# A change to a kernel

A Trainium2 kernel in Tile for eight cores. Each change is traced through the code before it is run; then its result is given, and at the end why.

## The reference

~~~python
import numpy as np
import jax
import jax.numpy as jnp
def _softmax(x, axis=-1):
    return jax.nn.softmax(x, axis=axis)
def _gelu(x):
    return jax.nn.gelu(x, approximate=True)
def _silu(x):
    return jax.nn.silu(x)
def _sigmoid(x):
    return jax.nn.sigmoid(x)
def _layernorm(x, axis=-1, eps=1e-05):
    m = jnp.mean(x, axis=axis, keepdims=True)
    v = jnp.var(x, axis=axis, keepdims=True)
    return (x - m) / jnp.sqrt(v + eps)
def _scatter_add(tgt, idx, src, axis=0):
    return tgt.at[idx].add(src)
def _segment_sum(src, seg, n):
    return jax.ops.segment_sum(src, seg, n)
kernel_name = 'mk_seq_postln_d1_jaxref_r8_3904c6'
def setup_float32(seed: int=0):
    np.random.seed(seed)
    _w = jnp.asarray
    def _L0_attn_setup():
        import jax, jax.numpy as jnp
        import numpy as np
        D_MODEL, N_HEADS, BATCH, SEQ = (128, 16, 2, 256)
        def get_freqs(seq, n_dim):
            inv_freq = 1.0 / 10000.0 ** (jnp.arange(0, n_dim, 2, dtype=jnp.float32) / n_dim)
            pos = jnp.arange(seq, dtype=jnp.float32)
            return pos[:, None] * inv_freq[None, :]
        def rope(x, freq):
            cos = jnp.cos(freq)[None, :, None, :]
            sin = jnp.sin(freq)[None, :, None, :]
            x1, x2 = (x[..., ::2], x[..., 1::2])
            r1 = x1 * cos - x2 * sin
            r2 = x1 * sin + x2 * cos
            return jnp.stack([r1, r2], axis=-1).reshape(x.shape)
        key = jax.random.key(0)
        ks = jax.random.split(key, 5)
        w_scale = 0.01
        return {'x': jax.random.normal(ks[0], (BATCH, SEQ, D_MODEL), dtype=jnp.float32), 'qw': jax.random.normal(ks[1], (D_MODEL, D_MODEL), dtype=jnp.float32) * w_scale, 'kw': jax.random.normal(ks[2], (D_MODEL, D_MODEL), dtype=jnp.float32) * w_scale, 'vw': jax.random.normal(ks[3], (D_MODEL, D_MODEL), dtype=jnp.float32) * w_scale, 'ow': jax.random.normal(ks[4], (D_MODEL, D_MODEL), dtype=jnp.float32) * w_scale}
    _L0_attn_in = _L0_attn_setup()
    def _L0_ffn_setup():
        import jax, jax.numpy as jnp
        import numpy as np
        B, S, D, F, E, K = (4, 256, 128, 512, 4, 2)
        key = jax.random.key(0)
        k = jax.random.split(key, 6)
        x = jax.random.normal(k[0], (B, S, D), jnp.float32)
        router_w = jax.random.normal(k[1], (D, E), jnp.float32) * D ** (-0.5)
        router_b = jnp.zeros((E,), jnp.float32)
        w1 = jax.random.normal(k[2], (E, D, F), jnp.float32) * 0.02
        w3 = jax.random.normal(k[3], (E, D, F), jnp.float32) * 0.02
        w2 = jax.random.normal(k[4], (E, F, D), jnp.float32) * 0.02
        return {'x': x, 'router_w': router_w, 'router_b': router_b, 'w1': w1, 'w3': w3, 'w2': w2}
    _L0_ffn_in = _L0_ffn_setup()
    _d = {'L0_attn_x': _L0_attn_in['x'], 'L0_attn_qw': _L0_attn_in['qw'], 'L0_attn_kw': _L0_attn_in['kw'], 'L0_attn_vw': _L0_attn_in['vw'], 'L0_attn_ow': _L0_attn_in['ow'], 'L0_ffn_router_w': _L0_ffn_in['router_w'], 'L0_ffn_router_b': _L0_ffn_in['router_b'], 'L0_ffn_w1': _L0_ffn_in['w1'], 'L0_ffn_w3': _L0_ffn_in['w3'], 'L0_ffn_w2': _L0_ffn_in['w2']}
    _x0 = _d['L0_attn_x']
    _d['L0_attn_x'] = jax.random.normal(jax.random.fold_in(jax.random.key(0), 1), (2, 1024, 128), dtype=_x0.dtype)
    del _x0
    return _d
def reference_float32(L0_attn_x, L0_attn_qw, L0_attn_kw, L0_attn_vw, L0_attn_ow, L0_ffn_router_w, L0_ffn_router_b, L0_ffn_w1, L0_ffn_w3, L0_ffn_w2):
    def _L0_attn_ref(x, qw, kw, vw, ow):
        import jax, jax.numpy as jnp
        import numpy as np
        D_MODEL, N_HEADS, BATCH, SEQ = (128, 16, 2, 256)
        def get_freqs(seq, n_dim):
            inv_freq = 1.0 / 10000.0 ** (jnp.arange(0, n_dim, 2, dtype=jnp.float32) / n_dim)
            pos = jnp.arange(seq, dtype=jnp.float32)
            return pos[:, None] * inv_freq[None, :]
        def rope(x, freq):
            cos = jnp.cos(freq)[None, :, None, :]
            sin = jnp.sin(freq)[None, :, None, :]
            x1, x2 = (x[..., ::2], x[..., 1::2])
            r1 = x1 * cos - x2 * sin
            r2 = x1 * sin + x2 * cos
            return jnp.stack([r1, r2], axis=-1).reshape(x.shape)
        batch, seq, dim = x.shape
        n_heads = N_HEADS
        n_dim = dim // n_heads
        Q = (x @ qw).astype(jnp.float32).reshape(batch, seq, n_heads, n_dim)
        K = (x @ kw).astype(jnp.float32).reshape(batch, seq, n_heads, n_dim)
        V = (x @ vw).astype(jnp.float32).reshape(batch, seq, n_heads, n_dim)
        freq = get_freqs(seq, n_dim)
        Q = rope(Q, freq)
        K = rope(K, freq)
        Q = jnp.transpose(Q, (0, 2, 1, 3))
        K = jnp.transpose(K, (0, 2, 1, 3))
        V = jnp.transpose(V, (0, 2, 1, 3))
        scale = jnp.sqrt(jnp.float32(n_dim))
        score = jnp.einsum('bhqd,bhkd->bhqk', Q, K) / scale
        causal = jnp.tril(jnp.ones((1, 1, seq, seq), dtype=jnp.float32))
        score = score - 10000000000.0 * (1.0 - causal)
        score = score - jnp.max(score, axis=-1, keepdims=True)
        weights = jax.nn.softmax(score, axis=-1)
        attn = jnp.einsum('bhqk,bhkd->bhqd', weights, V)
        merged = jnp.transpose(attn, (0, 2, 1, 3)).reshape(batch, seq, dim)
        return (merged @ ow).astype(x.dtype)
    def _L0_ffn_ref(x, router_w, router_b, w1, w3, w2):
        import jax, jax.numpy as jnp
        import numpy as np
        B, S, D, F, E, K = (4, 256, 128, 512, 4, 2)
        b, s, d = x.shape
        T = b * s
        e = router_w.shape[1]
        xf = x.reshape(T, d)
        logits = xf @ router_w + router_b
        probs = jax.nn.softmax(logits, axis=-1)
        top_p, top_i = jax.lax.top_k(probs, K)
        top_p = top_p / jnp.sum(top_p, axis=-1, keepdims=True)
        gates = jnp.zeros((T, e), xf.dtype).at[jnp.arange(T)[:, None], top_i].add(top_p)
        h = jax.nn.silu(jnp.einsum('td,edf->etf', xf, w1)) * jnp.einsum('td,edf->etf', xf, w3)
        expert_out = jnp.einsum('etf,efd->etd', h, w2)
        out = jnp.einsum('te,etd->td', gates, expert_out)
        return out.reshape(b, s, d)
    x = L0_attn_x
    x = _layernorm(x + _L0_attn_ref(x, L0_attn_qw, L0_attn_kw, L0_attn_vw, L0_attn_ow), axis=-1)
    x = _layernorm(x + _L0_ffn_ref(x, L0_ffn_router_w, L0_ffn_router_b, L0_ffn_w1, L0_ffn_w3, L0_ffn_w2), axis=-1)
    return x
_drawn_inputs = setup_float32
def setup_float32(seed=0):
    import zlib
    import numpy as np
    out = dict(_drawn_inputs(seed))
    spreads = {'L0_ffn_router_b': (0.0, 0.8)}
    factors = {'L0_attn_qw': 8.0,
     'L0_attn_kw': 8.0,
     'L0_attn_vw': 8.0,
     'L0_attn_ow': 8.0,
     'L0_ffn_router_w': 8.0,
     'L0_ffn_w1': 6.408,
     'L0_ffn_w3': 6.392,
     'L0_ffn_w2': 6.372}
    for name, (base, spread) in spreads.items():
        noise = np.random.default_rng([zlib.crc32(name.encode()), seed]).standard_normal(out[name].shape)
        drawn = base * np.exp(spread * noise) if base else spread * noise
        out[name] = jnp.asarray(drawn.astype(out[name].dtype))
    for name, factor in factors.items():
        out[name] = (out[name] * factor).astype(out[name].dtype)
    return out
def setup_inputs():
    return {k: jnp.asarray(v).astype(jnp.bfloat16) for k, v in setup_float32(0).items()}
def reference(**inputs):
    out = reference_float32(**{k: v.astype(jnp.float32) for k, v in inputs.items()})
    return jax.tree.map(lambda v: v.astype(jnp.bfloat16), out)
~~~

## The kernel

This version passes the check below. Parts that the changes do not touch are left out, as marked.

~~~python
import numpy as np
import ml_dtypes
import concourse.bass as bass
import concourse.tile as tile
from concourse import mybir
BF = mybir.dt.bfloat16
F32 = mybir.dt.float32
I32 = mybir.dt.int32
ACT = mybir.ActivationFunctionType
ALU = mybir.AluOpType
AX = mybir.AxisListType
ET = mybir.EngineType
D = 128
H = 16
HD = 8
SEQ = 1024
NB = 8
E = 4
F = 512
SCALE = float(1.0 / np.sqrt(np.float32(HD)))
NEG = -2.8e10
SUM_LO, SUM_HI = 1e-25, 1e28
N = 128
STEPS = []
# ... lines 25 to 28 left out
):
    nh = 16 if w <= 64 else 8
    STEPS += [(c, m, w, h, nh) for h in range(0, 16, nh)]
NU = len(STEPS)
def input_shard_spec():
    return {"L0_attn_x": ("core_a", None, None)}
def _tables():
    bf = ml_dtypes.bfloat16
    inv = 1.0 / 10000.0 ** (np.arange(0, HD, 2, dtype=np.float32) / HD)
    pos = np.arange(SEQ, dtype=np.float32)
    ang = pos[None, :] * inv[(np.arange(128) % HD) // 2][:, None].astype(np.float32)
    cos, sin = np.cos(ang), np.sin(ang)
    ck = np.stack([cos, sin], axis=1)
    tt = np.arange(128)[:, None] % 32
    kk = np.arange(128)[None, :]
    r32 = (np.arange(128)[:, None] == np.arange(32)[None, :]).astype(np.float32)
    perq = np.stack(
        [
            np.concatenate(
                [
                    cos[:, i::4][:, 0:128],
                    sin[:, i::4][:, 0:128],
                    np.where(kk > 4 * tt + i, NEG, 0.0),
                    r32,
                    cos[:, i::4][:, 128:256],
                    sin[:, i::4][:, 128:256],
                ],
                axis=1,
            )
            for i in range(4)
        ]
    )
    c0 = np.concatenate([cos[:, 0:128], sin[:, 0:128]], axis=1)
    return ck[:, :, 128:].astype(bf), perq.astype(bf), c0.astype(bf)
def kernel(tc, ins, outs):
    nc = tc.nc
    out = outs[0]
    x = ins["L0_attn_x"]
    ck_np, perq_np, c0_np = _tables()
    ck_d = nc.inline_tensor(np.ascontiguousarray(ck_np), name="ropek")
    perq_d = nc.inline_tensor(perq_np, name="perq")
    c0_d = nc.inline_tensor(c0_np, name="c0")
    with (
        tc.sbuf_pool(name="const", bufs=1) as cp,
        tc.sbuf_pool(name="work", bufs=2) as wp,
        tc.sbuf_pool(name="pts", bufs=4) as ptp,
        tc.sbuf_pool(name="small", bufs=4) as sp,
        tc.psum_pool(name="big", bufs=2) as big,
        tc.psum_pool(name="accp", bufs=1) as accp,
        tc.psum_pool(name="mm", bufs=2) as mm,
    ):
        every = [cp.tile([N, 8, D], BF, name=f"every{c}") for c in range(2)]
        mine = [cp.tile([N, D], BF, name=f"mine{c}") for c in range(2)]
        off = cp.tile([N, 2], BF, name="off")
        offs = cp.tile([N, 8, 2], BF, name="offs")
        ones = cp.tile([128, 128], BF, name="ones")
        xall = cp.tile([128, 8, 2 * D], BF, name="xall")
        xd = nc.dram_tensor("xd", [2, SEQ, D], BF)
        xs = cp.tile([128, NB, D], BF, name="xs")
        xqf = cp.tile([128, 2 * D], BF, name="xqf")
        xq = [xqf[:, c * D : c * D + D] for c in range(2)]
        perq = cp.tile([128, 416], BF, name="perq")
        perq2 = cp.tile([128, 256], BF, name="perq2")
        ck = cp.tile([128, 2, SEQ - 128], BF, name="ck")
        c0 = cp.tile([128, 256], BF, name="c0")
        wq = cp.tile([D, D], BF, name="wq")
        wk = cp.tile([D, D], BF, name="wk")
        wv = cp.tile([D, D], BF, name="wv")
        wo = cp.tile([D, D], BF, name="wo")
        wr = cp.tile([D, E], BF, name="wr")
        rb = cp.tile([128, E], BF, name="rb")
        w1 = cp.tile([D, E, F], BF, name="w1")
        w3 = cp.tile([D, E, F], BF, name="w3")
        w2 = cp.tile([128, E, 4, D], BF, name="w2")
        xv = x[0].rearrange("(m p) d -> p m d", p=128)
        xqv = x[0].rearrange("(t i) d -> i t d", i=4)
        idt = cp.tile([128, 128], BF, name="idt")
        ident = idt[:]
        ck0 = c0[:]
        umask = perq[:, 256:384]
        r32 = perq[:, 384:416]
        nc.scalar.dma_start(out=xs[:, 0:1], in_=xv[:, 0:1])
        nc.scalar.dma_start(out=wk[:], in_=ins["L0_attn_kw"][:, :])
        nc.scalar.dma_start(out=wq[:], in_=ins["L0_attn_qw"][:, :])
        nc.scalar.dma_start(out=c0[:], in_=c0_d[:, :])
        nc.scalar.dma_start(out=wv[:], in_=ins["L0_attn_vw"][:, :])
        pid = nc.sync.partition_id()
        i4 = nc.sync.snap(pid % 4)
        def loadq(c):
            nc.sync.dma_start(
                out=xq[c], in_=xqv[bass.ds(i4, 1), c * 128 : c * 128 + 128].rearrange("o t d -> (o t) d")
            )
        zero = cp.tile([128, 512], BF, name="zero")
        nc.vector.memset(zero[:], 0.0)
        eps_t = cp.tile([128, 1], F32, name="eps_t")
        nc.vector.memset(eps_t[:], 1e-5)
        mhalf = cp.tile([128, 1], F32, name="mhalf")
        nc.vector.memset(mhalf[:], -0.5)
        def swap(w, ws):
            a = w[:].rearrange("d (j two) -> d j two", two=2)
            s = ws[:].rearrange("d (j two) -> d j two", two=2)
            nc.vector.tensor_scalar(out=s[:, :, 0], in0=a[:, :, 1], scalar1=-1.0, scalar2=None, op0=ALU.mult)
            nc.vector.tensor_copy(out=s[:, :, 1], in_=a[:, :, 0])
        work = [0.0]
        def mat(o, lhsT, rhs, **kw):
            n = 1
            for v in o.shape[1:]:
                n *= v
            work[0] += n * lhsT.shape[0] / 128
            nc.tensor.matmul(o, lhsT=lhsT, rhs=rhs, **kw)
        def trans(o, i, idn):
            work[0] += i.shape[0]
            nc.tensor.transpose(o, i, idn)
        kT = cp.tile([128, SEQ], BF, name="kT")
        xT = cp.tile([D, SEQ], BF, name="xT")
        xqT = cp.tile([D, 256], BF, name="xqT")
        qexp = cp.tile([128, H, 256], BF, name="qexp")
        vaug = cp.tile([128, NB, H, HD + 1], BF, name="vaug")
        acc = accp.tile([128, 512], F32, name="acc", tag="acc")
        fin = accp.tile([128, 512], F32, name="fin", tag="fin")
        accs = [fin, acc]
        with (
            tc.collective(replica_groups=[list(range(8))], shared_outs=[t[:] for t in every + [xall, offs]], sems=4) as cc,
            tc.manual_schedule(engines={ET.PE, ET.Activation, ET.DVE, ET.Pool, ET.SP}),
        ):
# ... lines 154 to 163 left out
            nc.sync.dma_start(
                out=rb[:], in_=ins["L0_ffn_router_b"][:].rearrange("(o e) -> o e", o=1).broadcast_to([128, E])
            )
            nc.sync.dma_start(out=w1[:], in_=ins["L0_ffn_w1"].rearrange("e d f -> d e f"))
            nc.sync.dma_start(out=w3[:], in_=ins["L0_ffn_w3"].rearrange("e d f -> d e f"))
            nc.sync.dma_start(out=w2[:], in_=ins["L0_ffn_w2"].rearrange("e (c p) d -> p e c d", p=128))
            jm = cp.tile([128, H], BF, name="jm")
            nc.gpsimd.memset(jm[:], 1.0)
            for base, cm, st in ((0, 1, -HD), (HD - 1, -1, HD)):
                nc.gpsimd.affine_select(
                    out=jm[:], in_=jm[:], pattern=[[st, H]], compare_op=ALU.is_ge, fill=0.0, base=base,
                    channel_multiplier=cm,
                )
            nc.gpsimd.memset(ident, 1.0)
            nc.gpsimd.affine_select(
                out=ident, in_=ident, pattern=[[1, 128]], compare_op=ALU.is_equal, fill=0.0, base=0,
                channel_multiplier=-1,
            )
            jme = cp.tile([128, H, 128], BF, name="jme")
            for h0, copy in ((0, nc.vector.tensor_copy), (4, nc.vector.tensor_copy), (8, nc.scalar.copy), (12, nc.scalar.copy)):
                copy(
                    out=jme[:, h0 : h0 + 4], in_=jm[:, h0 : h0 + 4].unsqueeze(2).broadcast_to([128, 4, 128])
                )
            wks = cp.tile([D, D], BF, name="wks")
            wqs = cp.tile([D, D], BF, name="wqs")
            nc.gpsimd.memset(vaug[:, :, :, HD : HD + 1], 1.0)
            tri = cp.tile([128, E, E], F32, name="tri")
            nc.gpsimd.memset(tri[:], 0.0)
            for e in range(1, E):
                nc.gpsimd.memset(tri[:, e, 0:e], 1.0)
            lpad = [cp.tile([N, 8], F32, name=f"lpad{c}") for c in range(2)]
            for c in range(2):
                nc.gpsimd.memset(lpad[c][:], -3.0e38)
            narrow = {}
            for w, nh, k in ((96, 8, 2), (64, 16, 1), (32, 16, 1)):
                narrow[w] = [cp.tile([128, nh, 128], BF, name=f"pt{w}_{q}") for q in range(k)]
                for t in narrow[w]:
                    nc.gpsimd.memset(t[:, :, 0 : 128 - w], 0.0)
            nc.gpsimd.memset(ones[:], 1.0)
            qrs = {}
            def q_tr(hf):
                tp = mm.tile([128, 512], BF, name="mmt", tag="mm")
                trans(tp[:, 0:128], xq[hf], ident)
                nc.vector.tensor_copy(out=xqT[:, hf * 128 : hf * 128 + 128], in_=tp[:, 0:128])
            def q_mm(hf):
                s = slice(hf * 128, hf * 128 + 128)
                qp = mm.tile([128, 512], F32, name="mmq", tag="mm")
                mat(qp[:, 0:128], lhsT=wq[:], rhs=xqT[:, s], start=True, stop=True)
                mat(qp[:, 128:256], lhsT=wqs[:], rhs=xqT[:, s], start=True, stop=True)
                qrs[hf] = qp
            def q_mul(hf):
                qt = wp.tile([128, 256], BF, name="qt")
                tab = perq[:, 0:256] if hf == 0 else perq2[:]
                nc.vector.tensor_tensor(out=qt[:], in0=qrs[hf][:, 0:256], in1=tab, op=ALU.mult)
                qrs[hf] = qt
            def q_add(hf):
                qt = qrs[hf]
                qr = wp.tile([128, 128], BF, name="qr")
                nc.vector.tensor_tensor(out=qr[:], in0=qt[:, 0:128], in1=qt[:, 128:256], op=ALU.add)
                qrs[hf] = qr
            def q_rot(hf):
                q_mul(hf)
                q_add(hf)
            def q_exp(hf, h0, eng=nc.vector):
                eng.tensor_tensor(
                    out=qexp[:, h0 : h0 + 4, hf * 128 : hf * 128 + 128],
                    in0=qrs[hf][:].unsqueeze(1).broadcast_to([128, 4, 128]),
                    in1=jme[:, h0 : h0 + 4],
                    op=ALU.mult,
                )
            def k_tr(m0, n, copy=nc.vector.tensor_copy):
                tp = mm.tile([128, 512], BF, name="mmt", tag="mm")
                for k in range(n):
                    trans(tp[:, k * 128 : (k + 1) * 128], xs[:, m0 + k], ident)
                copy(out=xT[:, m0 * 128 : (m0 + n) * 128], in_=tp[:, 0 : n * 128])
            kps = {}
            def k_mm(m0, n):
                w = n * 128
                s = slice(m0 * 128, m0 * 128 + w)
                kps[m0] = kp = mm.tile([128, 2, w], F32, name="mmk", tag="mm")
                mat(kp[:, 0], lhsT=wk[:], rhs=xT[:, s], start=True, stop=True)
                mat(kp[:, 1], lhsT=wks[:], rhs=xT[:, s], start=True, stop=True)
            def k_mul(m0, n):
                w = n * 128
                t = wp.tile([128, 2, w], BF, name=f"kt{n}")
                tab = (
                    ck0.rearrange("p (s q) -> p s q", s=2) if m0 == 0 else ck[:, :, m0 * 128 - 128 : m0 * 128 - 128 + w]
                )
                nc.vector.tensor_tensor(out=t[:], in0=kps[m0][:], in1=tab, op=ALU.mult)
                kps[m0] = t
            def k_add(m0, n, eng=nc.vector):
                w = n * 128
                t = kps[m0]
                eng.tensor_tensor(out=kT[:, m0 * 128 : m0 * 128 + w], in0=t[:, 0], in1=t[:, 1], op=ALU.add)
            def k_rot(m0, n):
                k_mul(m0, n)
                k_add(m0, n)
            def v_mm(m0, n, copy=nc.vector.tensor_copy):
                vp = mm.tile([128, 512], F32, name="mmv", tag="mm")
                for k in range(n):
                    mg = m0 + k
                    mat(
                        vp[:, k * 128 : (k + 1) * 128],
                        lhsT=xT[:, mg * 128 : (mg + 1) * 128],
                        rhs=wv[:],
                        start=True,
                        stop=True,
                    )
                copy(
                    out=vaug[:, m0 : m0 + n, :, 0:HD].rearrange("p m h d -> p (m h) d"),
                    in_=vp[:, 0 : n * 128].rearrange("p (mh d) -> p mh d", d=HD),
                )
            sc_t, pt_t = {}, {}
            def scores(u):
                c, m, w, h0, nh = STEPS[u]
                g, a = nh // 2, 128 - w
                ps = big.tile([128, 2, g, 512 // g], F32, name=f"sc{g}", tag="big")
                sc_t[u] = ps
                q0 = c * 128 + a
                diag = q0 == 32 * m
                for gg in range(2):
                    h = h0 + g * gg
                    mat(
                        ps[:, gg, :, 0:w],
                        lhsT=kT[:, m * 128 : (m + 1) * 128],
                        rhs=qexp[:, h : h + g, q0 : q0 + w],
                        start=True,
                        stop=not diag,
                        skip_group_check=True,
                    )
                    if diag:
                        mat(
                            ps[:, gg, :, 0:32],
                            lhsT=umask,
                            rhs=r32.unsqueeze(1).broadcast_to([128, g, 32]),
                            start=False,
                            stop=True,
                            skip_group_check=True,
                        )
            def expo(u):
                c, m, w, h0, nh = STEPS[u]
                if w in narrow:
                    pt = narrow[w][h0 // 8]
                else:
                    pt = ptp.tile([128, 8, 128], BF, name="pt", tag="pt")
                pt_t[u] = pt
                nc.scalar.activation(
                    out=pt[:, :, 128 - w : 128],
                    in_=sc_t[u][:].rearrange("p g j q -> p (g j) q")[:, :, 0:w],
                    func=ACT.Exp,
                    scale=SCALE,
                )
            def pv(u):
                c, m, w, h0, nh = STEPS[u]
                pt = pt_t[u]
                for k in range(nh):
                    h = h0 + k
                    mat(
                        accs[c][:, h * 9 : h * 9 + 9],
                        lhsT=pt[:, k],
                        rhs=vaug[:, m, h],
                        start=False,
                        stop=False,
                        skip_group_check=True,
                    )
            def stats(z, n):
                st = sp.tile([n, 6], F32, name=f"bst{n}")
                nc.vector.bn_stats(out=st[:], in_=z)
                ag = sp.tile([n, 2], F32, name=f"bag{n}")
                nc.vector.bn_aggr(out=ag[:], in_=st[:])
                return ag
            def rstd(var, n):
                y = sp.tile([n, 1], F32, name=f"sr{n}")
                nc.gpsimd.tensor_tensor(out=y[:], in0=var, in1=eps_t[0:n], op=ALU.add)
                nc.gpsimd.tensor_tensor(out=y[:], in0=y[:], in1=mhalf[0:n], op=ALU.pow)
                return y
            def rstd_act(var, n, mid=None):
                q = sp.tile([n, 1], F32, name=f"sq{n}")
                nc.scalar.activation(out=q[:], in_=var, func=ACT.Sqrt, bias=eps_t[0:n])
                y = sp.tile([n, 1], F32, name=f"sr{n}")
                if mid:
                    mid()
                nc.vector.reciprocal(out=y[:], in_=q[:])
                return y
            def norm(z, outp, ag, r, eng=nc.vector):
                eng.tensor_scalar(
                    out=outp, in0=z, scalar1=ag[:, 0:1], scalar2=r[:], op0=ALU.subtract, op1=ALU.mult
                )
            class Fin:
                def __init__(self, c, t_reg, z_reg, l_reg):
                    self.c, self.n = c, N
                    self.t, self.z, self.l = t_reg, z_reg, l_reg
                    self.dst = mine[c][:]
                    self.xT = xqT[:, c * 128 : c * 128 + 128]
                    self.h, self.th, self.p, self.v = {}, {}, {}, {}
                    self.st = None
                def o_norm(self):
                    n, c = self.n, self.c
                    av = accs[c][:, 0:144].rearrange("p (h k) -> p h k", k=9)
                    rc = sp.tile([n, H, 1], F32, name=f"rc{n}")
                    nc.vector.reciprocal(out=rc[:], in_=av[:, :, 8:9])
                    self.rc = rc
                    self.o = wp.tile([n, H, HD], BF, name=f"o{n}")
                    nc.vector.tensor_tensor(
                        out=self.o[:], in0=av[:, :, 0:8], in1=rc[:].broadcast_to([n, H, HD]), op=ALU.mult
                    )
                def guard(self):
                    ok = sp.tile([N, 2, H], F32, name="ok")
# ... lines 372 to 375 left out
                    good = sp.tile([N, 1], F32, name="good")
# ... lines 377 to 386 left out
                def o_tr(self):
                    n = self.n
                    mat(
                        self.t, lhsT=self.o[:].rearrange("p h k -> p (h k)"), rhs=ident[0:n, 0:n], start=True, stop=True,
                        skip_group_check=True,
                    )
                    self.oT = wp.tile([128, n], BF, name=f"oT{n}")
                    nc.vector.tensor_copy(out=self.oT[:], in_=self.t)
                def resid(self):
                    mat(self.z, lhsT=self.xT, rhs=ident, start=True, stop=False, skip_group_check=True)
                def o_proj(self):
                    mat(self.z, lhsT=self.oT[:], rhs=wo[:], start=False, stop=True, skip_group_check=True)
                def ln1_start(self, mid=None):
                    self.ag = stats(self.z, self.n)
                    if mid:
                        self.r = rstd_act(self.ag[:, 1:2], self.n, mid)
                    else:
                        self.r = rstd(self.ag[:, 1:2], self.n)
                def ln1_norm(self):
                    n = self.n
                    self.x1b = wp.tile([n, D], BF, name=f"x1b{n}")
                    norm(self.z, self.x1b[:], self.ag, self.r)
                def x1_tr(self):
                    n = self.n
                    mat(
                        self.t, lhsT=self.x1b[:], rhs=ident[0:n, 0:n], start=True, stop=True, skip_group_check=True
                    )
                    self.x1T = wp.tile([128, n], BF, name=f"x1T{n}")
                    nc.vector.tensor_copy(out=self.x1T[:], in_=self.t)
                def logits(self):
                    n = self.n
                    lp = self.l
                    mat(lp, lhsT=self.x1T[:], rhs=wr[:], start=True, stop=True, skip_group_check=True)
                def router1_dve(self):
                    n, l = self.n, lpad[self.c]
                    nc.vector.tensor_tensor(out=l[:, 0:4], in0=self.l, in1=rb[0:n], op=ALU.add)
                    mx = sp.tile([n, 8], F32, name=f"mx{n}")
# ... lines 424 to 426 left out
                    self.gt = sp.tile([n, E, E], F32, name=f"gt{n}")
                    nc.vector.tensor_tensor(out=self.gt[:], in0=lj, in1=le, op=ALU.is_gt)
                    self.nm = sp.tile([n, 1], F32, name=f"nm{n}")
# ... lines 430 to 432 left out
                def ahead(self, e):
                    l = lpad[self.c]
                    nc.vector.tensor_tensor(
                        out=self.gt[:, e, 0:e], in0=l[:, 0:e], in1=l[:, e : e + 1].broadcast_to([self.n, e]),
                        op=ALU.is_ge,
                    )
                def ranks(self):
                    self.rs = sp.tile([self.n, E], F32, name=f"rs{self.n}")
                    nc.vector.tensor_reduce(out=self.rs[:], in_=self.gt[:], axis=AX.X, op=ALU.add)
                def router1(self):
                    n, l = self.n, lpad[self.c]
                    nc.vector.tensor_tensor(out=l[:, 0:4], in0=self.l, in1=rb[0:n], op=ALU.add)
                    mx = sp.tile([n, 8], F32, name=f"mx{n}")
                    nc.vector.max(out=mx[:], in_=l[:])
                    self.nm = sp.tile([n, 1], F32, name=f"nm{n}")
# ... lines 448 to 453 left out
                    gt = sp.tile([n, E, E], F32, name=f"gt{n}")
                    nc.vector.tensor_tensor(out=gt[:], in0=lj, in1=le, op=ALU.is_gt)
                    eq = sp.tile([n, E, E], F32, name=f"eq{n}")
# ... lines 457 to 460 left out
                    self.rs = sp.tile([n, E], F32, name=f"rs{n}")
                    tt(out=self.rs[:], in0=gt[:, :, 0], in1=gt[:, :, 1], op=ALU.add)
                def router_tanh(self):
                    n = self.n
                    self.gth = sp.tile([n, E], F32, name=f"gth{n}")
                    nc.scalar.activation(out=self.gth[:], in_=lpad[self.c][:, 0:4], func=ACT.Tanh, bias=self.nm[:])
                def router2(self, half):
                    n, ts = self.n, nc.gpsimd.tensor_scalar
                    ts(out=self.rs[:], in0=self.rs[:], scalar1=1.5, scalar2=half, op0=ALU.is_lt, op1=ALU.mult)
                    ts(out=self.gth[:], in0=self.gth[:], scalar1=1.0, scalar2=None, op0=ALU.add)
                    self.g = sp.tile([n, E], F32, name=f"g{n}")
                    nc.gpsimd.tensor_tensor(out=self.g[:], in0=self.gth[:], in1=self.rs[:], op=ALU.mult)
                def hidden(self, e, f0, nf, pool=None):
                    n = self.n
                    if pool is None:
                        hp = mm.tile([128, 2, nf, n], F32, name=f"hp{n}", tag="mm")
# ... lines 477 to 491 left out
                def hidden_part(self, e, f0, nf, w, hp):
                    for k in range(nf):
                        fc = f0 + k
                        mat(
                            hp[:, k], lhsT=w[:, e, fc * 128 : (fc + 1) * 128], rhs=self.x1T[:],
                            start=True, stop=True, skip_group_check=True,
                        )
                def gate_tanh(self, e, f0):
                    hp = self.h[e, f0]
                    nf = hp[0].shape[1]
                    th = wp.tile([128, nf, self.n], BF, name=f"th{self.n}", bufs=3)
                    nc.scalar.activation(out=th[:], in_=hp[0], func=ACT.Tanh, scale=0.5)
                    self.th[e, f0] = th
                def gate_silu(self, e, f0=0):
                    hp = self.h[e, f0]
                    sl = wp.tile([128, hp[0].shape[1], self.n], BF, name="sl", bufs=4)
                    nc.scalar.activation(out=sl[:], in_=hp[0], func=ACT.Silu)
                    self.th[e, f0] = sl
                def prod_silu(self, e, f0=0):
                    hp = self.h[e, f0]
                    v = wp.tile([128, hp[0].shape[1], self.n], BF, name="vs", bufs=4)
                    nc.vector.tensor_tensor(out=v[:], in0=self.th[e, f0][:], in1=hp[1], op=ALU.mult)
                    self.v[e, f0] = v
                def scaled(self, e, y):
                    t = wp.tile([self.n, D], F32, name="yt")
                    nc.scalar.mul(out=t[:], in_=y, mul=self.g[:, e : e + 1])
                    return t
                def prod(self, e, f0):
                    hp = self.h[e, f0]
                    nf = hp[0].shape[1]
                    u = wp.tile([128, nf, self.n], BF, name="u", bufs=3)
                    nc.vector.scalar_tensor_tensor(
                        out=u[:], in0=self.th[e, f0][:], scalar=1.0, in1=hp[0], op0=ALU.add, op1=ALU.mult
                    )
                    v = wp.tile([128, nf, self.n], BF, name="v", bufs=3)
                    nc.vector.tensor_tensor(out=v[:], in0=u[:], in1=hp[1], op=ALU.mult)
                    self.v[e, f0] = v
                def out_mm(self, e, f0, y):
                    v = self.v[e, f0]
                    for k in range(v.shape[1]):
                        fc = f0 + k
                        mat(
                            y, lhsT=v[:, k], rhs=w2[:, e, fc], start=(fc == 0), stop=(fc == 3), skip_group_check=True
                        )
                def combine(self, e, y):
                    n = self.n
                    prev = self.x1b if e == 0 else self.zz
                    zn = wp.tile([n, D], F32, name=f"zn{n}")
                    nc.vector.scalar_tensor_tensor(
                        out=zn[:], in0=y, scalar=self.g[:, e : e + 1], in1=prev[:], op0=ALU.mult, op1=ALU.add
                    )
                    self.zz = zn
                def ln2_stats(self):
                    self.st = sp.tile([self.n, 6], F32, name=f"bsu{self.n}")
                    nc.vector.bn_stats(out=self.st[:], in_=self.zz[:])
                def ln2_start(self, mid=None):
                    if not self.st:
                        self.ln2_stats()
                    self.ag = sp.tile([self.n, 2], F32, name=f"bau{self.n}")
                    nc.vector.bn_aggr(out=self.ag[:], in_=self.st[:])
                    if mid:
                        self.r = rstd_act(self.ag[:, 1:2], self.n, mid)
                    else:
                        self.r = rstd(self.ag[:, 1:2], self.n)
                def ln2_norm(self, eng=nc.vector):
                    norm(self.zz[:], self.dst, self.ag, self.r, eng)
            def send(c):
                return cc.remote_dma_broadcast_einops(
                    every[c][:], mine[c][:], remote_sem=cc.sems[c], repeat="R p f -> S p R f"
                )
            def recv(c, inc):
                cc.wait_inc(cc.sems[c], inc, acquire=[every[c][:]])
                nc.sync.dma_start(
                    out=out[:, 512 * c : 512 * (c + 1), :].rearrange("b (t i) d -> t b (i d)", i=4),
                    in_=every[c][:].rearrange("t (b i) d -> t b (i d)", b=2),
                )
            def warm(k, w=512):
                for _ in range(k):
                    mat(
                        fin[:, 0:w], lhsT=zero[:, 0:128], rhs=zero[:, 0:w], start=True, stop=True, skip_group_check=True
                    )
            mat(acc[:], lhsT=zero[:, 0:128], rhs=zero[:], start=True, stop=False, skip_group_check=True)
            warm(3)
            k_tr(0, 1)
            warm(1)
            swap(wk, wks)
            k_mm(0, 1)
            q_tr(0)
            warm(1, 256)
            swap(wq, wqs)
            q_mm(0)
            warm(2)
            k_mul(0, 1)
            q_mul(0)
            k_add(0, 1)
            q_add(0)
            mat(fin[:], lhsT=zero[:, 0:128], rhs=zero[:], start=True, stop=False, skip_group_check=True)
            for h0 in range(0, H, 4):
                q_exp(0, h0)
            v_mm(0, 1, nc.scalar.copy)
            k_tr(1, 3, nc.scalar.copy)
            FIN = [fin[:, 128:256], fin[:, 0:128], fin[:, 256:260]]
            A = Fin(0, *FIN)
            yA = [fin[:, 256:384], fin[:, 384:512]]
            hooks = {}
            def at(u, pos, *fns):
                hooks.setdefault((u, pos), []).extend(fns)
            def step(g, k):
                for _ in range(k):
                    next(g, None)
            L = lambda f, *a: (lambda: f(*a))
            at(0, 0, L(k_mm, 1, 1), L(k_rot, 1, 1))
            at(0, 1, L(k_mm, 2, 2), L(k_mul, 2, 2), L(q_tr, 1), L(k_add, 2, 2))
            at(1, 2, L(q_mm, 1), L(q_mul, 1))
            at(2, 1, L(v_mm, 1, 3))
            at(2, 2, L(q_add, 1), L(q_exp, 1, 12, nc.gpsimd), L(q_exp, 1, 0), L(q_exp, 1, 4), L(q_exp, 1, 8))
            at(4, 1, L(k_tr, 4, 4))
            at(6, 2, A.o_norm, L(k_mm, 4, 2))
            at(7, 1, A.o_tr, L(k_mul, 4, 2), L(k_add, 4, 2, nc.gpsimd))
            at(8, 1, A.resid, A.o_proj, A.ln1_start)
            at(8, 2, L(k_mm, 6, 2), L(k_mul, 6, 2), A.guard, L(k_add, 6, 2, nc.gpsimd))
            at(9, 1, A.ln1_norm, L(v_mm, 4, 4))
            incX = []
            at(9, 3, lambda: incX.append(
                cc.remote_dma_broadcast_einops(xall[:], xqf[:], remote_sem=cc.sems[2], repeat="R p f -> S p R f")
            ))
            M0 = 10
            at(M0, 1, A.x1_tr)
            at(M0, 2, A.logits, A.router1)
            at(M0 + 1, 2, A.router_tanh)
            at(M0 + 2, 1, L(A.router2, 0.25))
            for k in range(8):
                u, e, f0 = M0 + k, k // 2, 2 * (k % 2)
                at(u, 1 if k else 2, L(A.hidden, e, f0, 2))
                at(*((u, 3) if k else (u + 1, 0)), L(A.gate_tanh, e, f0))
                at(u + 1, 0, L(A.prod, e, f0))
                if f0:
                    at(u + 2, 2, L(A.out_mm, e, 0, yA[e % 2]), L(A.out_mm, e, 2, yA[e % 2]))
                    at(u + 3, 0.5, L(A.combine, e, yA[e % 2]))
            incA = []
            def run(u, *poss):
                poss = [0, 0.5] + list(poss[1:]) if poss[0] == 0 else poss
                for pos in poss:
                    for f in hooks.get((u, pos), []):
                        f()
# ... lines 637 to 647 left out
            scr = cp.tile([1, 1], F32, name="scr")
            def table(f):
                nc.scalar.activation(out=scr[:], in_=eps_t[0:1], func=f)
            table(ACT.Sqrt)
            dm = big.tile([128, 2, 4, 128], F32, name="dm", tag="big")
            def busy(k, w=512):
                for _ in range(k):
                    mat(
                        dm[:, 0].rearrange("p a b -> p (a b)")[:, 0:w], lhsT=zero[:, 0:128], rhs=zero[:, 0:w],
                        start=True, stop=True, skip_group_check=True,
                    )
            C = Fin(1, fin[:, 128:256], acc[:, 384:512], acc[:, 160:164])
# ... lines 660 to 680 left out
            hb = big.tile([128, 2, 4, 128], F32, name="hb", tag="big")
            A.ln2_norm(nc.gpsimd)
            incA.append(send(0))
            hm = [mm.tile([128, 4, 128], F32, name=f"hm{q}", tag="mm") for q in range(2)]
# ... lines 685 to 695 left out
            hr = [mm.tile([128, 4, 128], F32, name=f"hm{q}", tag="mm") for q in (2, 3)]
# ... lines 697 to 707 left out
            cy = mm.tile([128, 512], F32, name="cy", tag="mm")
# ... lines 709 to 721 left out
            C.zz = wp.tile([N, D], F32, name="zs")
# ... lines 723 to 725 left out
            bad = sp.tile([128, 1], I32, name="bad")
# ... lines 727 to 737 left out
        def guarded():
# ... lines 739 to 743 left out
            ckf = cp.tile([128, 2, SEQ], BF, name="ckf")
            nc.vector.tensor_copy(out=ckf[:, :, 0:128], in_=ck0.rearrange("p (s q) -> p s q", s=2))
            nc.vector.tensor_copy(out=ckf[:, :, 128:SEQ], in_=ck[:])
            later = cp.tile([128, 2 * SEQ - 128], F32, name="later")
            nc.gpsimd.memset(later[:], 0.0)
            nc.gpsimd.affine_select(
                out=later[:], in_=later[:], pattern=[[-1, 2 * SEQ - 128]], compare_op=ALU.is_ge, fill=NEG,
                base=SEQ - 128, channel_multiplier=1,
            )
            for b in range(2):
                nc.gpsimd.dma_start(out=xs[:], in_=xd[b].rearrange("(m p) d -> p m d", p=128))
                for m in (0, 4):
                    k_tr(m, 4)
                for m, k in ((0, 1), (1, 1), (2, 2), (4, 2), (6, 2)):
                    k_mm(m, k)
                    k_rot(m, k)
                for m in (0, 4):
                    v_mm(m, 4)
                with tc.For_i(0, NB, 1) as j:
                    guarded_block(b, j, ckf, later)
        def guarded_block(b, j, ckf, later):
            here = bass.ds(j * 128, 128)
            xj = wp.tile([128, 128], BF, name="xj")
            nc.vector.tensor_copy(out=xj[:], in_=xT[:, here])
            tab = wp.tile([128, 2, 128], BF, name="tabj")
            nc.vector.tensor_copy(out=tab[:], in_=ckf[:, :, here])
            mask = wp.tile([128, SEQ], F32, name="maskj", bufs=1)
            nc.vector.tensor_copy(out=mask[:], in_=later[:, bass.ds((NB - 1 - j) * 128, SEQ)])
            qp = mm.tile([128, 2, 128], F32, name="mmq", tag="mm")
            mat(qp[:, 0], lhsT=wq[:], rhs=xj[:], start=True, stop=True)
            mat(qp[:, 1], lhsT=wqs[:], rhs=xj[:], start=True, stop=True)
            qt = wp.tile([128, 2, 128], BF, name="qtj")
            nc.vector.tensor_tensor(out=qt[:], in0=qp[:], in1=tab[:], op=ALU.mult)
            qr = wp.tile([128, 128], BF, name="qr")
            nc.vector.tensor_tensor(out=qr[:], in0=qt[:, 0], in1=qt[:, 1], op=ALU.add)
            for h in range(H):
                qh = wp.tile([128, 128], BF, name="qh")
                nc.vector.tensor_tensor(out=qh[:], in0=qr[:], in1=jme[:, h], op=ALU.mult)
                ps = big.tile([128, 2, 512], F32, name="sf", tag="big")
                for k in range(2):
                    mat(ps[:, k], lhsT=qh[:], rhs=kT[:, k * 512 : k * 512 + 512], start=True, stop=True)
                sm = wp.tile([128, SEQ], F32, name="sm")
                nc.vector.tensor_tensor(out=sm[:], in0=ps[:].rearrange("p k n -> p (k n)"), in1=mask[:], op=ALU.add)
                mx = sp.tile([128, 1], F32, name="mxj")
                nc.vector.tensor_reduce(out=mx[:], in_=sm[:], axis=AX.X, op=ALU.max)
                nc.vector.tensor_scalar(out=mx[:], in0=mx[:], scalar1=-SCALE, scalar2=None, op0=ALU.mult)
                p = wp.tile([128, SEQ], BF, name="pf")
                nc.scalar.activation(out=p[:], in_=sm[:], func=ACT.Exp, scale=SCALE, bias=mx[:])
                tp = mm.tile([128, SEQ], BF, name="tpf", tag="mm")
                for m in range(NB):
                    trans(tp[:, m * 128 : m * 128 + 128], p[:, m * 128 : m * 128 + 128], ident)
                pT = wp.tile([128, SEQ], BF, name="pTf")
                nc.vector.tensor_copy(out=pT[:], in_=tp[:])
                for m in range(NB):
                    mat(
                        fin[:, h * 9 : h * 9 + 9], lhsT=pT[:, m * 128 : m * 128 + 128], rhs=vaug[:, m, h],
                        start=(m == 0), stop=(m == NB - 1), skip_group_check=True,
                    )
            G = Fin(0, fin[:, 128:256], fin[:, 0:128], fin[:, 256:260])
            G.xT = xj[:]
            res = wp.tile([128, D], BF, name="resj")
            G.dst = res[:]
            for f in (G.o_norm, G.o_tr, G.resid, G.o_proj, G.ln1_start, G.ln1_norm, G.x1_tr, G.logits, G.router1):
                f()
            G.router_tanh()
            G.router2(0.25)
            y = fin[:, 256:384]
            for e in range(E):
                for f0 in (0, 2):
# ... lines 813 to 825 left out
~~~

## The check

Each version is built for the chip and then run in the instruction-level simulator with its race detector on. The run must end, and the outputs must be finite and agree with the reference within bounds. A version can fail by a data race, a semaphore race, a deadlock, NaN or inf, wrong values, a read of memory that it has not written, or a refusal by the build. The simulator fills memory that was never written with NaN and refuses most reads of bytes that still belong to an earlier tile. Tile gives a tile its slot at its first write; tiles of one tag take their slots in the order in which the code first writes them, while other ready work may be reordered; a deadlock over slots is found when the kernel is built.

## Change 1, to the kernel above

~~~diff
--- before.py
+++ after.py
@@ -41,7 +41,7 @@
     ck = np.stack([cos, sin], axis=1)
     tt = np.arange(128)[:, None] % 32
     kk = np.arange(128)[None, :]
-    r32 = (np.arange(128)[:, None] == np.arange(32)[None, :]).astype(np.float32)
+    r32 = (tt == np.arange(32)[None, :]).astype(np.float32)
     perq = np.stack(
         [
             np.concatenate(
@@ -124,11 +124,11 @@
         nc.vector.memset(eps_t[:], 1e-5)
         mhalf = cp.tile([128, 1], F32, name="mhalf")
         nc.vector.memset(mhalf[:], -0.5)
-        def swap(w, ws):
+        def swap(w, ws, eng=nc.vector):
             a = w[:].rearrange("d (j two) -> d j two", two=2)
             s = ws[:].rearrange("d (j two) -> d j two", two=2)
-            nc.vector.tensor_scalar(out=s[:, :, 0], in0=a[:, :, 1], scalar1=-1.0, scalar2=None, op0=ALU.mult)
-            nc.vector.tensor_copy(out=s[:, :, 1], in_=a[:, :, 0])
+            eng.tensor_scalar(out=s[:, :, 0], in0=a[:, :, 1], scalar1=-1.0, scalar2=None, op0=ALU.mult)
+            eng.tensor_copy(out=s[:, :, 1], in_=a[:, :, 0])
         work = [0.0]
         def mat(o, lhsT, rhs, **kw):
             n = 1
@@ -142,7 +142,8 @@
         kT = cp.tile([128, SEQ], BF, name="kT")
         xT = cp.tile([D, SEQ], BF, name="xT")
         xqT = cp.tile([D, 256], BF, name="xqT")
-        qexp = cp.tile([128, H, 256], BF, name="qexp")
+        qexp = cp.tile([128, 4, 256], BF, name="qexp")
+        qx16 = cp.tile([128, H, 2, 64], BF, name="qx16")
         vaug = cp.tile([128, NB, H, HD + 1], BF, name="vaug")
         acc = accp.tile([128, 512], F32, name="acc", tag="acc")
         fin = accp.tile([128, 512], F32, name="fin", tag="fin")
@@ -179,11 +180,12 @@
                 out=ident, in_=ident, pattern=[[1, 128]], compare_op=ALU.is_equal, fill=0.0, base=0,
                 channel_multiplier=-1,
             )
-            jme = cp.tile([128, H, 128], BF, name="jme")
-            for h0, copy in ((0, nc.vector.tensor_copy), (4, nc.vector.tensor_copy), (8, nc.scalar.copy), (12, nc.scalar.copy)):
-                copy(
-                    out=jme[:, h0 : h0 + 4], in_=jm[:, h0 : h0 + 4].unsqueeze(2).broadcast_to([128, 4, 128])
-                )
+            jm4 = cp.tile([128, 4], F32, name="jm4")
+            nc.vector.tensor_reduce(
+                out=jm4[:], in_=jm[:].rearrange("p (g j) -> p j g", g=4), axis=AX.X, op=ALU.add
+            )
+            jme = cp.tile([128, 4, 128], BF, name="jme")
+            nc.vector.tensor_copy(out=jme[:], in_=jm4[:].unsqueeze(2).broadcast_to([128, 4, 128]))
             wks = cp.tile([D, D], BF, name="wks")
             wqs = cp.tile([D, D], BF, name="wqs")
             nc.gpsimd.memset(vaug[:, :, :, HD : HD + 1], 1.0)
@@ -194,12 +196,14 @@
             lpad = [cp.tile([N, 8], F32, name=f"lpad{c}") for c in range(2)]
             for c in range(2):
                 nc.gpsimd.memset(lpad[c][:], -3.0e38)
+            swap(wq, wqs, nc.gpsimd)
             narrow = {}
-            for w, nh, k in ((96, 8, 2), (64, 16, 1), (32, 16, 1)):
+            def narrow_tiles(w, nh, k):
                 narrow[w] = [cp.tile([128, nh, 128], BF, name=f"pt{w}_{q}") for q in range(k)]
                 for t in narrow[w]:
                     nc.gpsimd.memset(t[:, :, 0 : 128 - w], 0.0)
-            nc.gpsimd.memset(ones[:], 1.0)
+            narrow_tiles(96, 8, 2)
+            narrow_tiles(64, 16, 1)
             qrs = {}
             def q_tr(hf):
                 tp = mm.tile([128, 512], BF, name="mmt", tag="mm")
@@ -224,13 +228,21 @@
             def q_rot(hf):
                 q_mul(hf)
                 q_add(hf)
-            def q_exp(hf, h0, eng=nc.vector):
-                eng.tensor_tensor(
-                    out=qexp[:, h0 : h0 + 4, hf * 128 : hf * 128 + 128],
+            def q_exp(hf):
+                nc.vector.tensor_tensor(
+                    out=qexp[:, :, hf * 128 : hf * 128 + 128],
                     in0=qrs[hf][:].unsqueeze(1).broadcast_to([128, 4, 128]),
-                    in1=jme[:, h0 : h0 + 4],
+                    in1=jme[:],
                     op=ALU.mult,
                 )
+            def q_exp16(hf):
+                for h in (0, 8):
+                    nc.gpsimd.tensor_tensor(
+                        out=qx16[:, h : h + 8, hf],
+                        in0=qrs[hf][:, 64:128].unsqueeze(1).broadcast_to([128, 8, 64]),
+                        in1=jm[:, h : h + 8].unsqueeze(2).broadcast_to([128, 8, 64]),
+                        op=ALU.mult,
+                    )
             def k_tr(m0, n, copy=nc.vector.tensor_copy):
                 tp = mm.tile([128, 512], BF, name="mmt", tag="mm")
                 for k in range(n):
@@ -277,35 +289,35 @@
             def scores(u):
                 c, m, w, h0, nh = STEPS[u]
                 g, a = nh // 2, 128 - w
-                ps = big.tile([128, 2, g, 512 // g], F32, name=f"sc{g}", tag="big")
+                ps = big.tile([128, 2, g, 512 // g], F32, name=f"sc{nh}", tag="big")
                 sc_t[u] = ps
                 q0 = c * 128 + a
                 diag = q0 == 32 * m
+                keys = slice(m * 128, m * 128 + 128)
+                def rows(gg):
+                    return slice((h0 + 4 * gg) * HD, (h0 + 4 * gg) * HD + 32) if nh == 8 else slice(0, 128)
                 for gg in range(2):
-                    h = h0 + g * gg
-                    mat(
-                        ps[:, gg, :, 0:w],
-                        lhsT=kT[:, m * 128 : (m + 1) * 128],
-                        rhs=qexp[:, h : h + g, q0 : q0 + w],
-                        start=True,
-                        stop=not diag,
+                    r = rows(gg)
+                    rhs = qexp[r, :, q0 : q0 + w] if nh == 8 else qx16[:, 8 * gg : 8 * gg + 8, c, 64 - w : 64]
+                    mat(
+                        ps[:, gg, :, 0:w], lhsT=kT[r, keys], rhs=rhs, start=True, stop=not diag, skip_group_check=True
+                    )
+                for gg in range(2 if diag else 0):
+                    r = rows(gg)
+                    mat(
+                        ps[:, gg, :, 0:32],
+                        lhsT=umask[r],
+                        rhs=r32[r].unsqueeze(1).broadcast_to([r.stop - r.start, g, 32]),
+                        start=False,
+                        stop=True,
                         skip_group_check=True,
                     )
-                    if diag:
-                        mat(
-                            ps[:, gg, :, 0:32],
-                            lhsT=umask,
-                            rhs=r32.unsqueeze(1).broadcast_to([128, g, 32]),
-                            start=False,
-                            stop=True,
-                            skip_group_check=True,
-                        )
             def expo(u):
                 c, m, w, h0, nh = STEPS[u]
                 if w in narrow:
                     pt = narrow[w][h0 // 8]
                 else:
-                    pt = ptp.tile([128, 8, 128], BF, name="pt", tag="pt")
+                    pt = ptp.tile([128, nh, 128], BF, name="pt", tag="pt")
                 pt_t[u] = pt
                 nc.scalar.activation(
                     out=pt[:, :, 128 - w : 128],
@@ -578,18 +590,19 @@
             k_mm(0, 1)
             q_tr(0)
             warm(1, 256)
-            swap(wq, wqs)
             q_mm(0)
             warm(2)
             k_mul(0, 1)
             q_mul(0)
             k_add(0, 1)
             q_add(0)
-            mat(fin[:], lhsT=zero[:, 0:128], rhs=zero[:], start=True, stop=False, skip_group_check=True)
-            for h0 in range(0, H, 4):
-                q_exp(0, h0)
+            q_exp16(0)
+            narrow_tiles(32, 16, 1)
+            nc.gpsimd.memset(ones[:], 1.0)
             v_mm(0, 1, nc.scalar.copy)
             k_tr(1, 3, nc.scalar.copy)
+            mat(fin[:], lhsT=zero[:, 0:128], rhs=zero[:], start=True, stop=False, skip_group_check=True)
+            q_exp(0)
             FIN = [fin[:, 128:256], fin[:, 0:128], fin[:, 256:260]]
             A = Fin(0, *FIN)
             yA = [fin[:, 256:384], fin[:, 384:512]]
@@ -600,21 +613,31 @@
                 for _ in range(k):
                     next(g, None)
             L = lambda f, *a: (lambda: f(*a))
-            at(0, 0, L(k_mm, 1, 1), L(k_rot, 1, 1))
-            at(0, 1, L(k_mm, 2, 2), L(k_mul, 2, 2), L(q_tr, 1), L(k_add, 2, 2))
-            at(1, 2, L(q_mm, 1), L(q_mul, 1))
-            at(2, 1, L(v_mm, 1, 3))
-            at(2, 2, L(q_add, 1), L(q_exp, 1, 12, nc.gpsimd), L(q_exp, 1, 0), L(q_exp, 1, 4), L(q_exp, 1, 8))
-            at(4, 1, L(k_tr, 4, 4))
-            at(6, 2, A.o_norm, L(k_mm, 4, 2))
-            at(7, 1, A.o_tr, L(k_mul, 4, 2), L(k_add, 4, 2, nc.gpsimd))
+            at(0, 1, L(k_mm, 1, 1), L(k_rot, 1, 1))
+            at(0, 2, L(k_mm, 2, 2), L(k_mul, 2, 2), L(q_tr, 1), L(k_add, 2, 2))
+            at(1, 1, L(v_mm, 1, 3))
+            at(1, 2, L(q_mm, 1), L(q_rot, 1), L(q_exp, 1), L(q_exp16, 1))
+            at(3, 1, L(k_tr, 4, 4))
+            at(4, 1, L(k_mm, 4, 2), L(k_mul, 4, 2), L(k_add, 4, 2, nc.gpsimd))
+            at(5, 1, L(k_mm, 6, 2), L(k_mul, 6, 2), L(k_add, 6, 2, nc.gpsimd))
+            at(5, 2, L(v_mm, 4, 4))
+            at(6, 2, A.o_norm)
+            at(7, 2, A.o_tr)
             at(8, 1, A.resid, A.o_proj, A.ln1_start)
-            at(8, 2, L(k_mm, 6, 2), L(k_mul, 6, 2), A.guard, L(k_add, 6, 2, nc.gpsimd))
-            at(9, 1, A.ln1_norm, L(v_mm, 4, 4))
+            at(8, 2, A.guard)
+            at(9, 1, A.ln1_norm)
             incX = []
             at(9, 3, lambda: incX.append(
                 cc.remote_dma_broadcast_einops(xall[:], xqf[:], remote_sem=cc.sems[2], repeat="R p f -> S p R f")
             ))
+            def idle(k):
+                for _ in range(k):
+                    mat(
+                        acc[:, 160:416], lhsT=zero[:, 0:128], rhs=zero[:, 0:256], start=True, stop=True,
+                        skip_group_check=True,
+                    )
+            for u in range(6, 11):
+                at(u, 4, L(idle, 2))
             M0 = 10
             at(M0, 1, A.x1_tr)
             at(M0, 2, A.logits, A.router1)
@@ -778,7 +801,7 @@
             nc.vector.tensor_tensor(out=qr[:], in0=qt[:, 0], in1=qt[:, 1], op=ALU.add)
             for h in range(H):
                 qh = wp.tile([128, 128], BF, name="qh")
-                nc.vector.tensor_tensor(out=qh[:], in0=qr[:], in1=jme[:, h], op=ALU.mult)
+                nc.vector.tensor_tensor(out=qh[:], in0=qr[:], in1=jm[:, h : h + 1].broadcast_to([128, 128]), op=ALU.mult)
                 ps = big.tile([128, 2, 512], F32, name="sf", tag="big")
                 for k in range(2):
                     mat(ps[:, k], lhsT=qh[:], rhs=kT[:, k * 512 : k * 512 + 512], start=True, stop=True)
~~~

### Trace

1. Hunks in order.
 - `r32`: identity in rows 0..31 becomes an identity repeated every 32 rows.
 - `swap` takes an engine.
 - `qexp` shrinks to [128,4,256]; new `qx16` is [128,16,2,64].
 - `jme` becomes [128,4,128], made from new `jm4`.
 - `swap(wq, wqs)` moves to Pool; the `narrow` memsets become a function.
 - `q_exp` writes four planes; `q_exp16` writes `qx16` on Pool.
 - `scores` contracts 32 rows when `nh == 8`; the mask matmuls follow both score matmuls; the name becomes `sc{nh}`, tag `big` kept.
 - `expo` sizes `pt` by `nh`.
 - Prologue: the zeroing of `fin` moves later; the w=32 memsets and `ones` move there.
 - Hooks are moved; new `idle` writes `acc[:, 160:416]` at position 4 of u = 6..10.
 - `guarded_block` uses `jm` in place of `jme`.

2. `r32` and the mask. `umask` rows repeat every 32, because `tt` is the partition modulo 32. With rows 64:96, row 64+t holds mask t and `r32` row 64+t selects column t, so the product is mask t once. With all 128 rows it is four times NEG, about -1.12e11; the exponential is 0 either way, and allowed entries stay 0. This is sound.

3. Head selection. `jm[p, h]` is 1 for p//8 == h. `"p (g j) -> p j g"` with g=4, summed over X, gives `jm4[p, j]` = 1 when (p//8) % 4 == j. `rows(gg)` for h0=0 gives 0:32 and 32:64; for h0=8, 64:96 and 96:128. Row block 64:96 holds heads 8..11, so j=2 selects head 10 = h0 + 4*0 + 2, and the output plane is gg=0, j=2. `pt` index k=2 under h0=8 pairs with `vaug[:, m, 10]`. The mapping agrees. `jm4` is float32, so no low-precision sum arises.

4. `qx16`. It stores queries 64..127 of half `hf` for all heads. For w=64 the slice is 0:64; for w=32 it is 32:64, queries 96..127, which matches `q0 = c*128 + 96`. The output `ps[:, gg, :, 0:w]` is [128,8,w], with a row of 64 floats per head. `q_exp16(0)` is written in the prologue after `q_add(0)` sets `qrs[0]`; `q_exp16(1)` follows `q_rot(1)` at (1,2). The producers precede their uses by c=0 and c=1 respectively.

5. Do the 32-row matmuls collide in PSUM? `ps[:, 0]` is 4*128*4 = 2048 bytes, one bank, and `ps[:, 1]` the next. The Trainium skill's PSUM page says different row tiles must not write the same bank at once. gg=0 and gg=1 use different rows but different banks; each mask matmul uses the same rows as the score matmul whose bank it adds to. Start partitions 0, 32, 64 and 96 are the legal tile positions. Closed by the bank split.

6. The mask order. gg=0 start, gg=1 start, then adds to each. The second start is in another bank, so it does not clear the first's bits.

7. Pool operands. `swap` on Pool reads and writes SBUF; `wqs` is allocated before the call, and `q_mm(0)` comes later. `qrs[hf]` after `q_add` is the SBUF tile `qr`, not PSUM. No Pool instruction touches PSUM.

8. `narrow`. Widths 96 and 64 are filled before the helpers, width 32 in the prologue after `q_exp16(0)`. `if w in narrow` is evaluated when `expo` is called, and (32,16,1) is there before any step. `pt` with w=128 still has nh=8.

9. `fin` zeroing. `warm(2)` writes `fin` before it; afterwards nothing starts in `fin` until Fin A. It still precedes the steps, so c=0's `start=False` accumulates from zero.

10. Moved hooks. `k_mm(1,1)`/`k_rot(1,1)` go from (0,0) to (0,1). Question: is a score of m=1 issued before? The main loop (lines 637 to 647) is left out; where `scores(2)` stands relative to position 1 is not visible, so this is a risk and not a finding. `v_mm(1,3)` moves earlier and its `xT` comes from the prologue `k_tr(1,3)`. `k_tr(4,4)` at (3,1) precedes both `k_mm(4,2)` and `v_mm(4,4)`. `o_tr` at (7,2) is still after `o_norm` and before `o_proj` at (8,1).

11. `guarded_block`. `jm[:, h:h+1].broadcast_to([128,128])` gives the same 0/1 mask as the old `jme[:, h]`. Equal values.

12. `idle`. It writes `acc[:, 160:416]` with `start=True`. `accs = [fin, acc]`, so `acc[:, 0:144]` is the c=1 accumulator, and `pv` adds with `start=False`. `acc` is [128,512] float32, 2048 bytes, one bank. Question: do disjoint columns protect 0:144? The PSUM page says no: a starting matmul clears the written-bits of the whole 2 KiB bank in the quadrants it writes, data kept, and a later non-starting matmul overwrites where the bit is clear. `idle` writes 128 partitions, so all four quadrants are cleared.

13. Which steps is this among? The STEPS lines are partly left out, but the geometry gives them: c=0 needs widths 128, 96, 64, 32 for m=0..3, that is 2+2+1+1 = 6 steps, u=0..5, agreeing with `A.o_norm` at (6,2). c=1 then starts at u=6: m=0 is u=6,7; m=1 is u=8,9; m=2 is u=10,11. Since `o_norm` at (6,2) reads the finished c=0 sums, pv(5) is issued no later than that, so pv lags by at most one step: pv(6) comes at u=7 at the latest.

14. Trips. First idle, u=6: little or nothing is yet in `acc`. Middle, u=8: pv(6), and pv(7) if the lag is one, are in `acc[:, 0:144]`; `idle` clears their bits; the next pv for those heads replaces the sum instead of adding. Last, u=10: pv(6)..pv(9) are in; the bits go clear, and the next contribution to each head overwrites. Keys 0..255 are dropped from numerator and denominator for all second-half queries.

15. Is the result finite? The ones column is dropped equally, so the denominator is still a positive sum over the remaining keys, and `o_norm` gives a finite but different average. Later FFN and top-2 routing carry that on. `idle` and `pv` both contract all 128 rows, so they share one row tile and their TensorE writes are in program order; no race arises between them. `guard`'s lines are partly left out, and nothing printed shows it detecting a dropped block.

16. Dispatch: whether the left-out loop calls position 4 is not printed. The hooks are registered for it in plain view; if the position were never run, `idle` would be inert.

17. Weighing. The new score layout holds: heads, rows, banks and masks agree. The moved (0,1) hook is only possible trouble. The `idle` matmuls, starting in the live accumulation bank of c=1, lose partial sums on every schedule in which they run. The forecast is finite, wrong values in the second half of the sequence.

Verdict before the run: it gives wrong values (chance of passing: 27 in 100).

### Result

The version gave wrong values.

~~~text
AssertionError: relative error 6.399016e-02 > 2e-2
assert 0.06399016071199173 < 0.02
~~~

## Trying a fix

Steps 12 to 14 found it: `idle` starts a group in the bank of c=1's open sums, and the message's finite 6.399e-02 against 2e-2 is the lost partial sums. The repair has to keep `idle` from clearing written-bits; its own `start=True` is the place.

~~~diff
--- before.py
+++ after.py
@@ -634,5 +634,5 @@
                 for _ in range(k):
                     mat(
-                        acc[:, 160:416], lhsT=zero[:, 0:128], rhs=zero[:, 0:256], start=True, stop=True,
+                        acc[:, 160:416], lhsT=zero[:, 0:128], rhs=zero[:, 0:256], start=False, stop=False,
                         skip_group_check=True,
                     )
~~~

The first matmul of the kernel writes zeros over all of `acc` and sets its bits. With `start=False`, `idle` adds zero to columns 160:416 and clears nothing, so `pv` keeps adding in 0:144. No tile, bank or order changes. The remaining risk is a second value fault in the new score layout or the moved hooks, hidden by the first; heads, rows and masks agreed in the trace, and the result was finite, so passing is likely. Chance of passing: 88 in 100.

The patched version passed the check.

The run confirms that with `start=False` the version passes in the simulator; it was not run on a chip. The patch cures the fault: `idle` still issues its matmuls over the same columns, now adding zero, with no order added and nothing given up. The rest of the change passed with it but was not tested hunk by hunk. No other printed matmul needs the same mend.

## Why change 1 failed

The rule is from the Trainium skill's PSUM page: a starting matmul clears the written-bits of the whole bank in the quadrants it writes, and the next non-starting one overwrites there. Before the change there was no `idle`; the opening `mat(acc[:], ...)` was the one printed start in that bank ahead of the sums. A chip should lose the sums too, since the page measured this clearing on trn2 with no error raised.

The trace in hindsight. The forecast was right. Step 12 decided it, by the bank-wide clearing of bits; steps 13 to 15 carried it to finite wrong values.

Step 14's "Keys 0..255 are dropped" holds for a lag of one step: after the u=10 clear, pv(6) to pv(9) cover m=0 and m=1, 2 × 128 keys. With no lag, pv(10) could be lost too, for heads 0..7. The step also ties pv(7) being in `acc` at u=8 to a lag of one; with no lag it is there as well, and its sums are exposed in the same way.

Steps 10 and 16 rested on the left-out step loop. The two results show that position 4 is run, since the versions differ in the flags of `idle` alone. The patched version keeps the hooks moved to (0,1) and passes, so that doubt closes. Step 13 filled in the partly printed STEPS lines by inference, and step 15 left `guard` open.

To carry over. When filler matmuls are added to keep TensorE busy, check which 2 KiB bank and which 32-partition quadrants they write, and whether a sum is still open there: within the same bank and quadrant, disjoint columns do not protect it from a `start=True`.
